# A change to a kernel

A Trainium2 kernel in raw Bass. Each change is traced through the code before it is run; then its result is given, and at the end why.

## The inputs

From the reference program:

~~~python
kernel_name = 'mk_decoder_preln_d1_seqx_r8_b1c0e4'
~~~

The reference program's inputs, by name, type and shape:

~~~text
x: float32 [16, 128, 256]
ctx_2048: float32 [16, 128, 256]
L0_attn_W_qkv: float32 [256, 768]
L0_attn_b_qkv: float32 [768]
L0_attn_W_out: float32 [256, 256]
L0_attn_b_out: float32 [256]
L0_xattn_Wh: float32 [2, 128, 128]
L0_xattn_wg_w: float32 [256, 256]
L0_xattn_wo_w: float32 [256, 256]
L0_xattn_gn_gamma: float32 [256]
L0_xattn_gn_beta: float32 [256]
L0_ffn_W_up: float32 [256, 256]
L0_ffn_W_down: float32 [256, 256]
L0_ffn_W_gate: float32 [8, 256]
L0_ffn_W_expert: float32 [256, 256]
~~~

## The kernel

This version passes the check below. Parts that the changes do not touch are left out, as marked.

~~~python
from contextlib import ExitStack
import concourse.bass as bass
from concourse import mybir
ALU = mybir.AluOpType
ACT = mybir.ActivationFunctionType
F32 = mybir.dt.float32
F32R = mybir.dt.float32r
BF16 = mybir.dt.bfloat16
AX_X = mybir.AxisListType.X
P = 128
LN_EPS = 1e-5
GN_EPS = 1e-3
WINDOW = 64
HEADS = 16
DH = 16
ATT_SCALE = float(DH) ** -0.5
def kernel_body(nc, x, ctx_in, first_in, w_qkv, const_in, weights_in, mask_in, out):
    B, S, D = x.shape
    KT = D // P
    TPC = 2
    NC = B // TPC
    TOK = TPC * P
    NW = S // WINDOW
    PAIRS = HEADS // 2
    ROWS = 2 * DH
    VW = DH + 1
    NU = P // ROWS
    W2 = KT * D
    E = weights_in.shape[1] // KT - 6 * D
    W_EX = KT * (D + E)
    STEPS = NC - 2
    IN_PASS = 2
    PART = (3 * W2 + W_EX) // STEPS
    assert S == P and D == 2 * P and NW == 2 and PART * STEPS == 3 * W2 + W_EX
    with ExitStack() as ctx:
        def sb(name, shape, dt=F32):
            return ctx.enter_context(nc.sbuf_tensor(name, shape, dt))
        def pb(name):
            return ctx.enter_context(nc.psum_tensor(name, [P, 512], F32))
        def sem(name):
            return ctx.enter_context(nc.semaphore(name))
        def pair(name, shape):
            return sb(name + "_hi", shape, F32R), sb(name + "_lo", shape, F32R)
# ... lines 44 to 84 left out
        def norm_set(m):
            return tuple(sb(f"{n}{m}", [P, TPC, w] if w else [P, TPC]) for n, w in
                         (("bn", 6), ("mv", 2), ("ve", 0), ("rs", 0), ("neg_mean", 0), ("shift", 0)))
# ... lines 88 to 97 left out
        def third_of(buffer, n, r):
            return buffer[:, :, :].rearrange("p a b -> p (a b)")[:, n * 2 * D:(n + 1) * 2 * D].rearrange(
                "p (a b) -> p a b", a=r)
        def sixth_of(n, r):
            return w_raw[:, n * 2 * D:(n + 1) * 2 * D].rearrange("p (a b) -> p a b", a=r)
# ... lines 103 to 112 left out
        def v_pair(c):
            if c < 3:
                return v_split[c][0][:, :, :], v_split[c][1][:, :, :]
            if c < 6:
                hi, lo = ((0, 1), (2, 3), (4, 5))[c - 3]
                return third_of(wqkv[hi // 3], hi % 3, KT), third_of(wqkv[lo // 3], lo % 3, KT)
            return wout if c == 6 else (x2nT_0[0][:, :, :], x2nT_0[1][:, :, :])
        def x1nT_of(c):
            if c == NC - 1:
                parts = x1nT_last
            elif c == NC - 2:
                parts = hT
            else:
                parts = x1nT_sets[max(0, c - IN_PASS)]
            return parts[0][:, :, :], parts[1][:, :, :]
# ... lines 128 to 139 left out
        def part_of(packed, first, width):
            return tuple(p.rearrange("p a b -> p (a b)")[:, first:first + KT * width]
                         .rearrange("p (k n) -> p k n", k=KT) for p in (packed[0][:, :, :], packed[1][:, :, :]))
# ... lines 143 to 160 left out
        x1nT_ps, w_ps, qp_ps, vx_ps, sc_ps = map(sem, "x1nT_ps w_ps qp_ps vx_ps sc_ps".split())
        s_ps, pT_ps, pv_ps = map(sem, "s_ps pT_ps pv_ps".split())
        k_sb, q_sb, vt_sb, x1_sb, w_sb, qp_sb, va_sb = map(
            sem, "k_sb q_sb vt_sb x1_sb w_sb qp_sb va_sb".split())
        kp_ps, kp_sb, xf_sb = map(sem, "kp_ps kp_sb xf_sb".split())
        hT_hi, hT_lo, attT_hi, attT_lo, x1nT_hi, x1nT_lo = map(
            sem, "hT_hi hT_lo attT_hi attT_lo x1nT_hi x1nT_lo".split())
        max_sb, sub_sb, exp_sb, pT_sb, rsum_sb, att_sb = map(sem, "max_sb sub_sb exp_sb pT_sb rsum_sb att_sb".split())
        kh_dma, vh_dma = map(sem, "kh_dma vh_dma".split())
# ... lines 170 to 186 left out
        def tiles(ap):
            return ap.rearrange("p (t d) -> p t d", t=TPC)
        def halves(bank, n=512):
            return bank[:, 0:n].rearrange("p (k n) -> p k n", k=KT)
        def gate(engine, c, k, done):
            engine.tensor_tensor(z_full[c % 2][:, k, :], yT[c % 2][:, k, :], wT_all[:, k, c, :],
                                 ALU.mult).then_inc(done, 1)
        def z_lo(engine, c, done):
            engine.tensor_tensor(zT[c % 2][1], z_full[c % 2], zT[c % 2][0].bitcast(F32),
                                 ALU.subtract).then_inc(done, 1)
        VALUE_ORDER = (0, 1, 2, 3, 4, 7, 5, 6)
        SPLIT_ORDER = (0, 1, 2, 4, 7, 5, 3, 6)
        O_BANKS = (o_bank, g_bank[1])
        WAKE = 21
        FILL = 5
# ... lines 202 to 206 left out
            def load_wqkv(m, landed):
                at = slice(m * D, (m + 1) * D)
                sp.dma_start(wqkv_raw[:, :, at], w_dram[:, :, at]).then_inc(landed, 16)
# ... lines 210 to 218 left out
            def spread_keys(c):
                sp.wait_ge(k_sb, c + 1)
                sp.wait_ge(s_ps, c)
                for n in range(P // DH):
                    rows = slice(DH * n, DH * n + DH)
                    sp.dma_start(k_two[rows, :, n % 2, :], kT[rows, :, :]).then_inc(kh_dma, 16)
            def spread_values(c):
                sp.wait_ge(vt_sb, c + 1)
                if c > 0:
                    sp.wait_ge(pv_ps, TPC * c)
                for w in range(NW):
                    for h in range(2):
                        sp.dma_start(v_pairs[WINDOW * h:WINDOW * (h + 1), :, w, h, :, :],
                                     v_tok[WINDOW * w:WINDOW * (w + 1), h, :, :, :]).then_inc(vh_dma, 16)
# ... lines 233 to 260 left out
            def rsqrt(c, mv, ve, rs, ag, pe, ps, eps):
                pool.wait_ge(ag, TPC * (c + 1))
                pool.tensor_tensor(ve[:, :], mv[:, :, 1], eps[:, :], ALU.add).then_inc(pe, 1)
                pool.wait_ge(pe, c + 1)
                pool.tensor_tensor(rs[:, :], ve[:, :], minus_half[:, :], ALU.pow).then_inc(ps, 1)
            def norm1(c):
                rsqrt(c, mv1, ve1, rs1, ag1, pe1, ps1, ln_eps)
                if c < 2:
                    return
                pool.tensor_tensor(neg1[:, :], mv1[:, :, 0], minus_one[:, :], ALU.mult).then_inc(nm1, 1)
                pool.wait_ge(ps1, c + 1)
                pool.wait_ge(nm1, c - 1)
                pool.wait_ge(hT_ps, c)
                for t in range(TPC):
                    pool.tensor_scalar(hn[:, t, :], x_all[:, c, t * D:(t + 1) * D], neg1[:, t:t + 1], rs1[:, t:t + 1],
                                       ALU.add, ALU.mult).then_inc(hn_sb, 1)
            def add_bias(c):
                pool.wait_ge(hn_sb, TPC * (c + 1))
                for t in range(TPC):
                    xt = x_all[:, c, t * D:(t + 1) * D]
                    pool.tensor_tensor(xt, xt, bout_sb, ALU.add).then_inc(xb_sb, 1)
            def split_later(s):
                pool.wait_ge(ld_w, 16)
                raw = w_raw[:, 2 * W2:].rearrange("p (a b) -> p a b", b=PART)[:, s, :]
                pool.tensor_copy(later[0][:, s, :], raw).then_inc(later_hi, 1)
                pool.wait_ge(later_hi, s + 1)
                pool.tensor_tensor(later[1][:, s, :], raw, later[0][:, s, :].bitcast(F32),
                                   ALU.subtract).then_inc(later_lo, 1)
            pool.memset(v_tok[:, :, :, :, DH:VW], 1.0).then_inc(pool_const, 1)
            pool.memset(v_pairs[:, :, :, :, :, :], 0.0).then_inc(pool_const, 1)
            norm1(0)
            norm1(1)
            pool.wait_ge(ld_const, 16)
            for t in range(TPC):
                pool.tensor_copy(bv_two[:, t * D:(t + 1) * D], bv_sb).then_inc(bv_twice, 1)
            pool.wait_ge(ld_wag, 16)
            def split_wag(m):
                raw = w_raw[:, m * W2:(m + 1) * W2].rearrange("p (k n) -> p k n", k=KT)
                pool.tensor_copy(wag[0][:, m], raw).then_inc(wag_hi, 1)
                pool.wait_ge(wag_hi, m + 1)
                pool.tensor_tensor(wag[1][:, m], raw, wag[0][:, m].bitcast(F32), ALU.subtract).then_inc(wag_lo, 1)
            split_wag(0)
            split_wag(1)
            add_bias(0)
            add_bias(1)
            def attention(i):
                if i == 0:
                    norm1(2)
                    add_bias(2)
                else:
                    rsqrt(i - 1, mv2, ve2, rs2, ag2, pe2, ps2, ln_eps)
                if i == 0:
                    pool.wait_ge(gram_sb_done, 1)
                    pool.tensor_copy(gram[0][:, :, :], gram_sb[:, :, :]).then_inc(gram_hi, 1)
                    pool.wait_ge(gram_hi, 1)
                    pool.tensor_tensor(gram[1][:, :, :], gram_sb[:, :, :], gram[0][:, :, :].bitcast(F32),
                                       ALU.subtract).then_inc(gram_lo, 1)
                if i + 3 < NC:
                    norm1(i + 3)
                    add_bias(i + 3)
                if i < STEPS:
                    split_later(i)
            for i in range(NC - 1):
                attention(i)
            def norm2(c):
                rsqrt(c, mv2, ve2, rs2, ag2, pe2, ps2, ln_eps)
            def scale_and_shift(c, tensors, nm, pe, ps, sh, eps):
                _, mv, ve, rs, neg_mean, shift = tensors[c % 2]
                pool.tensor_tensor(ve[:, :], mv[:, :, 1], eps[:, :], ALU.add).then_inc(pe, 1)
                pool.tensor_tensor(neg_mean[:, :], mv[:, :, 0], minus_one[:, :], ALU.mult).then_inc(nm, 1)
                pool.wait_ge(pe, c + 1)
                pool.tensor_tensor(rs[:, :], ve[:, :], minus_half[:, :], ALU.pow).then_inc(ps, 1)
                pool.wait_ge(nm, c + 1)
                pool.wait_ge(ps, c + 1)
                pool.tensor_tensor(shift[:, :], neg_mean[:, :], rs[:, :], ALU.mult).then_inc(sh, 1)
            def norm3(c):
                scale_and_shift(c, norm_o, nm3, pe3, ps3, sh3, gn_eps)
            def norm4(c):
                scale_and_shift(c, norm_x2, nm4, pe4, ps4, sh4, ln_eps)
            def add_moe(c):
                pool.tensor_tensor(x_all[:, c, :], x_all[:, c, :], moe.rearrange("p t d -> p (t d)"),
                                   ALU.add).then_inc(out_sb, 1)
            norm2(6)
            norm2(7)
            pool.wait_ge(ag3, 2)
            norm3(0)
            pool.wait_ge(ag3, 4)
            norm3(1)
            pool.wait_ge(ag3, 6)
            norm3(2)
            pool.wait_ge(ag3, 8)
            norm3(3)
            pool.wait_ge(ag3, 10)
            norm3(4)
            pool.wait_ge(yT_sb, 5)
            gate(pool, 2, 0, z0p_sb)
            pool.wait_ge(ag4, 2)
            norm4(0)
            pool.wait_ge(ag3, 12)
            norm3(5)
            pool.wait_ge(zTd_lo, 2)
            pool.wait_ge(zT_hi, 3)
            z_lo(pool, 2, zTp_lo)
            pool.wait_ge(zT_hi, 4)
            z_lo(pool, 3, zTp_lo)
            pool.wait_ge(ag4, 4)
            norm4(1)
            pool.wait_ge(yT_sb, 9)
            pool.wait_ge(zTp_lo, 1)
            gate(pool, 4, 0, z0p_sb)
            pool.wait_ge(ag4, 6)
            norm4(2)
            pool.wait_ge(ag3, 14)
            norm3(6)
            pool.wait_ge(ag4, 8)
            norm4(3)
            pool.wait_ge(dn_sb, 1)
            pool.wait_ge(moe_sb, 2)
            add_moe(0)
            pool.wait_ge(zT_hi, 5)
            z_lo(pool, 4, zTp_lo)
            pool.wait_ge(moe_sb, 4)
            pool.wait_ge(dn_sb, 2)
            add_moe(1)
            pool.wait_ge(ag3, 16)
            norm3(7)
            pool.wait_ge(zT_hi, 7)
            z_lo(pool, 6, zTp_lo)
            pool.wait_ge(ag4, 10)
            norm4(4)
            pool.wait_ge(dn_sb, 3)
            pool.wait_ge(moe_sb, 6)
            add_moe(2)
            pool.wait_ge(ag4, 12)
            norm4(5)
            pool.wait_ge(moe_sb, 8)
            pool.wait_ge(dn_sb, 4)
            add_moe(3)
            pool.wait_ge(ag4, 14)
            norm4(6)
            pool.wait_ge(moe_sb, 10)
            pool.wait_ge(dn_sb, 5)
            add_moe(4)
            pool.wait_ge(ag4, 16)
            norm4(7)
            pool.wait_ge(dn_sb, 6)
            pool.wait_ge(moe_sb, 12)
            add_moe(5)
        @block.scalar
        def _(act):
            act.dma_start(first_sb[:, :], first_in).then_inc(ld_first, 16)
            act.dma_start(mask_sb[:, :], mask_in).then_inc(ld_mask, 16)
            def copy_out(bank, dst, done):
                act.activation(dst, halves(bank), ACT.Copy).then_inc(done, 1)
            def hT_out(c, bank):
                act.wait_ge(hT_ps, c + 1)
                copy_out(bank, hT[0][:, :, :], hT_hi)
            def k_out(c, bank):
                act.wait_ge(k_ps, c + 1)
                for k in range(KT):
                    last = act.activation(kT[:, k, :], halves(bank)[:, k, :], ACT.Identity,
                                          bias=bqk_sb[:, KT + k:KT + k + 1])
                last.then_inc(k_sb, 1)
            def q_out(c, bank):
                act.wait_ge(q_ps, c + 1)
                for k in range(KT):
                    last = act.activation(qT[:, k, :], halves(bank)[:, k, :], ACT.Identity,
                                          bias=bqk_sb[:, k:k + 1])
                last.then_inc(q_sb, 1)
            def exps(i, j):
                act.wait_ge(sub_sb, NU * i + j + 1)
                p = probs[j]
                act.activation(p[:, :, :, :], p[:, :, :, :], ACT.Exp, scale=ATT_SCALE).then_inc(exp_sb, 1)
            def lay_mask(i, j):
                act.wait_ge(pT_sb, NU * i + j + 1)
                act.activation(u_bank[j][:, :], mask_full[:, :], ACT.Copy).then_inc(mask_laid, 1)
            def probsT_out(i, j):
                act.wait_ge(pT_ps, NU * i + j + 1)
                act.activation(probsT[j][:, :], u_bank[j][:, :], ACT.Copy).then_inc(pT_sb, 1)
            def gate_out(c, bank):
                act.activation(wT_all[:, :, c, :], halves(bank), ACT.Relu).then_inc(w_sb, 1)
            def early_values(c, bank):
                act.wait_ge(vx_ps, c + 1)
                copy_out(bank, v_early[c][:, :, :], va_sb)
            def whole_hi(c, copied):
                act.wait_ge(va_sb, copied)
                whole = v_early[c][:, :, :] if c < len(v_early) else v_all[:, c, :, :]
                act.activation(v_pair(c)[0], whole, ACT.Copy).then_inc(vs_hi, 1)
            def bank_hi(c, bank):
                act.wait_ge(vx_ps, VALUE_ORDER.index(c) + 1)
                act.activation(v_pair(c)[0], halves(bank), ACT.Copy).then_inc(vs_hi, 1)
            def attention(i):
                if 2 <= i < 2 + len(v_early):
                    whole_hi(i - 2, i - 1)
                exps(i, 0)
                k_out(i + 1, g_bank[0])
                exps(i, 1)
                probsT_out(i, 0)
                exps(i, 2)
                q_out(i + 1, g_bank[0])
                probsT_out(i, 1)
                exps(i, 3)
                probsT_out(i, 2)
                probsT_out(i, 3)
                if i + 2 < NC:
                    hT_out(i + 2, u_bank[0])
                if i == 0:
                    act.wait_ge(gram_ps, 1)
                    act.activation(gram_sb[:, :, :], halves(c_bank, KT * P), ACT.Copy).then_inc(gram_sb_done, 1)
                else:
                    act.wait_ge(x1nT_ps, i)
                    copy_out(u_bank[1], x1nT_of(i - 1)[0], x1nT_hi)
                if i < 2:
                    early_values(2 * i, g_bank[0])
                lay_mask(i, 2)
                lay_mask(i, 3)
                if i + 2 < NC:
                    act.wait_ge(hT_lo, i + 3)
                lay_mask(i, 0)
                if i > 0:
                    act.wait_ge(x1nT_lo, i)
                lay_mask(i, 1)
                gated = 0 < i <= IN_PASS
                if gated:
                    act.wait_ge(w_ps, i)
                    gate_out(i - 1, g_bank[0])
                if i > IN_PASS:
                    act.wait_ge(qp_ps, i)
                    copy_out(g_bank[0], qpT[:, :, :], qp_sb)
                if i == 0:
                    early_values(1, g_bank[0])
                act.wait_ge(attT_ps, i + 1)
                copy_out(o_bank, attT[0][:, :, :], attT_hi)
                if gated:
                    act.wait_ge(qp_ps, i)
                    copy_out(g_bank[1], qpT[:, :, :], qp_sb)
            act.wait_ge(zeros_set, 1)
            act.activation(exp_warm[:, :], zeros[:, 0:1], ACT.Exp)
            def wqkv_part(m, landed):
                at = slice(m * D, (m + 1) * D)
                act.wait_ge(landed, 16)
                act.activation(wqkv[0][:, :, at], wqkv_raw[:, :, at], ACT.Copy).then_inc(wqkv_hi, 1)
            wqkv_part(1, ld_wk)
            wqkv_part(0, ld_wq)
            act.wait_ge(mask_ps, 1)
            act.activation(mask_full[:, :], c_bank[:, :], ACT.Copy).then_inc(mask_full_sb, 1)
            act.wait_ge(mask_full_sb, 1)
            hT_out(0, g_bank[0])
            wqkv_part(2, ld_wv)
            act.wait_ge(ld_first, 16)
            k_out(0, g_bank[1])
            act.wait_ge(k_sb, 1)
            act.wait_ge(parity_set, 1)
            act.activation(k_two[:, :, 1, :], kT[:, :, :], ACT.Copy, scale=parity[:, 1:2]).then_inc(first_keys, 1)
            q_out(0, g_bank[0])
            hT_out(1, g_bank[1])
            for i in range(NC - 1):
                attention(i)
            def y_out(c, k, bank):
                act.activation(yT[c % 2][:, k, :], halves(bank)[:, k, :], ACT.Identity, scale=gb_sb[:, k:k + 1],
                               bias=gb_sb[:, KT + k:KT + k + 1]).then_inc(yT_sb, 1)
            def x2n_out(c, t, done):
                rs, shift = norm_x2[c % 2][3], norm_x2[c % 2][5]
                act.activation(x2n[c % 2][:, t, :], x_all[:, c, t * D:(t + 1) * D], ACT.Identity,
                               scale=rs[:, t:t + 1], bias=shift[:, t:t + 1]).then_inc(done, 1)
            def on_out(c, bank):
                rs, shift = norm_o[c % 2][3], norm_o[c % 2][5]
                for t in range(TPC):
                    act.activation(on[c % 2][:, t, :], bank[:, t * D:(t + 1) * D], ACT.Identity,
                                   scale=rs[:, t:t + 1], bias=shift[:, t:t + 1]).then_inc(on_sb, 1)
            def z_hi(c):
                act.activation(zT[c % 2][0], z_full[c % 2], ACT.Copy).then_inc(zT_hi, 1)
            def u_hi(c, bank):
                act.activation(uT[c % 2][0], halves(bank), ACT.Relu).then_inc(uT_hi, 1)
            def exp_out(c):
                act.activation(esec[c % 2][:, :], ldiff[c % 2][:, :], ACT.Exp).then_inc(es_sb, 1)
            def moe_out(c, banks):
                for t, bank in enumerate(banks):
                    act.activation(moe[:, t, :], bank[:, 0:D], ACT.Copy,
                                   scale=rw[c % 2][:, t:t + 1]).then_inc(moe_sb, 1)
            def attT_half(t, bank):
                act.wait_ge(attT_ps, NC + t)
                act.activation(attT[0][:, :, t * P:(t + 1) * P], halves(bank)[:, :, t * P:(t + 1) * P],
                               ACT.Copy).then_inc(attT_hi, 1)
            act.wait_ge(kp_ps, 1)
            copy_out(g_bank[0], kT[:, :, :], kp_sb)
            exps(NC - 1, 0)
            exps(NC - 1, 1)
            probsT_out(NC - 1, 0)
            act.wait_ge(vx_ps, 4)
            copy_out(o_bank, v_all[:, 3, :, :], va_sb)
            exps(NC - 1, 2)
            probsT_out(NC - 1, 1)
            bank_hi(4, g_bank[0])
            exps(NC - 1, 3)
            probsT_out(NC - 1, 2)
            probsT_out(NC - 1, 3)
            bank_hi(7, o_bank)
            attT_half(0, g_bank[0])
            act.wait_ge(x1nT_ps, 7)
            copy_out(u_bank[2], x1nT_of(6)[0], x1nT_hi)
            attT_half(1, u_bank[0])
            bank_hi(5, u_bank[3])
            whole_hi(3, 4)
            act.wait_ge(qp_ps, 7)
            act.wait_ge(sc_ps, 6)
            copy_out(u_bank[1], qpT[:, :, :], qp_sb)
            act.wait_ge(w_ps, 3)
            gate_out(2, g_bank[0])
            act.wait_ge(x1nT_ps, 8)
            copy_out(u_bank[2], x1nT_full, xf_sb)
            act.wait_ge(xf_sb, 1)
            act.activation(x1nT_of(7)[0], x1nT_full, ACT.Copy).then_inc(x1nT_hi, 1)
            act.wait_ge(y_ps, 9)
            bank_hi(6, u_bank[3])
            act.wait_ge(w_ps, 4)
            gate_out(3, u_bank[0])
            act.wait_ge(w_ps, 5)
            gate_out(4, g_bank[0])
            act.wait_ge(sh3, 1)
            on_out(0, o_bank)
            act.wait_ge(w_ps, 6)
            gate_out(5, u_bank[3])
            act.wait_ge(sh3, 2)
            on_out(1, u_bank[1])
            act.wait_ge(yT_ps, 1)
            y_out(0, 0, u_bank[2])
            y_out(0, 1, u_bank[2])
            act.wait_ge(w_ps, 7)
            gate_out(6, u_bank[0])
            act.wait_ge(z1_sb, 1)
            act.wait_ge(o_ps, 4)
            z_hi(0)
            act.wait_ge(sh3, 3)
            on_out(2, c_bank)
            act.wait_ge(yT_ps, 2)
            y_out(1, 0, u_bank[2])
            y_out(1, 1, u_bank[2])
            act.wait_ge(sh3, 4)
            on_out(3, o_bank)
            act.wait_ge(w_ps, 8)
            gate_out(7, u_bank[3])
            act.wait_ge(yT_ps, 3)
            y_out(2, 0, u_bank[2])
            y_out(2, 1, u_bank[2])
            act.wait_ge(sh3, 5)
            on_out(4, g_bank[0])
            act.wait_ge(z1_sb, 2)
            act.wait_ge(o_ps, 5)
            z_hi(1)
            act.wait_ge(z1_sb, 3)
            act.wait_ge(z0p_sb, 1)
            z_hi(2)
            act.wait_ge(yT_ps, 4)
            y_out(3, 0, u_bank[2])
            y_out(3, 1, u_bank[2])
            act.wait_ge(sh4, 1)
            x2n_out(0, 0, x2n0_sb)
            act.wait_ge(z1_sb, 4)
            act.wait_ge(z_ps, 2)
            z_hi(3)
            act.wait_ge(x2nT_ps, 1)
            copy_out(u_bank[3], x2nT[0][0], x2nT_hi)
            act.wait_ge(sh3, 6)
            on_out(5, u_bank[1])
            y_out(4, 0, u_bank[2])
            y_out(4, 1, u_bank[2])
            act.wait_ge(up_ps, 1)
            u_hi(0, u_bank[0])
            act.wait_ge(sh4, 2)
            x2n_out(1, 0, x2n0_sb)
            x2n_out(1, 1, x2na_sb)
            act.wait_ge(yT_ps, 6)
            y_out(5, 0, u_bank[2])
            act.wait_ge(x2nT_ps, 2)
            copy_out(u_bank[3], x2nT[1][0], x2nT_hi)
            act.wait_ge(ld_sb, 1)
            exp_out(0)
            act.wait_ge(sh4, 3)
            x2n_out(2, 0, x2n0_sb)
            act.wait_ge(sh3, 7)
# ... lines 642 to 728 left out
        def _(dve):
            def norm_stats(src, bn, mv, ag):
                for t in range(TPC):
                    dve.bn_stats(bn[:, t, :], src(t))
                dve.drain()
                for t in range(TPC):
                    dve.bn_aggr(mv[:, t, :], bn[:, t, :]).then_inc(ag, 1)
            def normalize(c, src, dst, mv, rs, ps, done):
                dve.wait_ge(ps, c + 1)
                for t in range(TPC):
                    dve.tensor_scalar(dst[:, t, :], src(t), mv[:, t, 0:1], rs[:, t:t + 1],
                                      ALU.subtract, ALU.mult).then_inc(done, 1)
            def x_tile(c):
                return lambda t: x_all[:, c, t * D:(t + 1) * D]
            def lo_of(bank, parts, done):
                dve.tensor_tensor(parts[1][:, :, :], halves(bank), parts[0][:, :, :].bitcast(F32),
                                  ALU.subtract).then_inc(done, 1)
            def hT_split(c, bank):
                dve.wait_ge(hT_hi, c + 1)
                lo_of(bank, hT, hT_lo)
            def soften(i, j):
                bank = u_bank[j][:, :].rearrange("p (g k) -> p g k", k=WINDOW)
                if j == 0:
                    dve.wait_ge(s_ps, i + 1)
                dve.tensor_reduce(rowmax[:, j, :], bank, AX_X, ALU.max).then_inc(max_sb, 1)
                dve.wait_ge(max_sb, NU * i + j + 1)
                dve.tensor_tensor(probs[j][:, :, :, :].rearrange("p u h k -> p (u h) k"), bank,
                                  rowmax[:, j, :].unsqueeze(2).broadcast_to([P, TPC * KT * 2, WINDOW]),
                                  ALU.subtract).then_inc(sub_sb, 1)
# ... lines 758 to 768 left out
            def att_out(i, t, bank):
                o = bank[:, 0:HEADS * VW].rearrange("p (h v) -> p h v", v=VW)
                dve.reciprocal(rsum[:, t, :], o[:, :, DH]).then_inc(rsum_sb, 1)
                dve.wait_ge(rsum_sb, TPC * i + t + 1)
                dve.tensor_tensor(att[:, t, :].rearrange("p (h d) -> p h d", d=DH), o[:, :, 0:DH],
                                  rsum[:, t, :].unsqueeze(2).broadcast_to([P, HEADS, DH]),
                                  ALU.mult).then_inc(att_sb, 1)
            def values_lo(c, whole):
                hi, lo = v_pair(c)
                dve.wait_ge(vs_hi, SPLIT_ORDER.index(c) + 1)
                dve.tensor_tensor(lo, whole, hi.bitcast(F32), ALU.subtract).then_inc(vs_lo, 1)
            def norm1_stats(c):
                if c == 0:
                    dve.wait_ge(ld_x0, 16)
                norm_stats(x_tile(c), bn1, mv1, ag1)
            def norm2(c):
                normalize(c, x_tile(c), x1n, mv2, rs2, ps2, x1n_sb)
            def norm2_stats(c):
                dve.wait_ge(x1_sb, c + 1)
                norm_stats(x_tile(c), bn2, mv2, ag2)
            def add_attention(c, bank):
                dve.wait_ge(y_ps, c + 1)
                dve.wait_ge(xb_sb, TPC * (c + 1))
                dve.tensor_tensor(x_all[:, c, :], bank[:, :], x_all[:, c, :], ALU.add).then_inc(x1_sb, 1)
            def attention(i):
                for j in range(3):
                    soften(i, j)
                if i == 0:
                    dve.wait_ge(ld_x2, 16)
                    norm1_stats(2)
                else:
                    add_attention(i - 1, g_bank[1])
                    norm2_stats(i - 1)
                soften(i, 3)
                if i > 0:
                    norm2(i - 1)
                v_out(i + 1, g_bank[1])
                if 2 <= i < 2 + len(v_early):
                    values_lo(i - 2, v_early[i - 2][:, :, :])
                if i + 2 < NC:
                    hT_split(i + 2, u_bank[0])
                if i > 0:
                    dve.wait_ge(x1nT_hi, i)
                    lo_of(u_bank[1], x1nT_of(i - 1), x1nT_lo)
                for t in range(TPC):
                    dve.wait_ge(pv_ps, TPC * i + t + 1)
                    att_out(i, t, O_BANKS[t])
                if i == 0:
                    dve.wait_ge(ld_x, 16)
                if i + 3 < NC:
                    norm1_stats(i + 3)
                dve.wait_ge(attT_hi, i + 1)
                lo_of(o_bank, attT, attT_lo)
            def norm1(c):
                normalize(c, x_tile(c), hn, mv1, rs1, ps1, hn_sb)
            def wqkv_part(n, m, landed):
                at = slice(m * D, (m + 1) * D)
                dve.wait_ge(landed, 16)
                dve.wait_ge(wqkv_hi, n + 1)
                dve.tensor_tensor(wqkv[1][:, :, at], wqkv_raw[:, :, at], wqkv[0][:, :, at].bitcast(F32),
                                  ALU.subtract).then_inc(wqkv_lo, 1)
# ... lines 830 to 851 left out
            def o_stats(c, bank):
                norm_stats(lambda t: bank[:, t * D:(t + 1) * D], norm_o[c % 2][0], norm_o[c % 2][1], ag3)
            def x2_out(c, bank):
                dve.tensor_tensor(x_all[:, c, :], bank[:, :], x_all[:, c, :], ALU.add).then_inc(x2_sb, 1)
            def x2_stats(c):
                norm_stats(x_tile(c), norm_x2[c % 2][0], norm_x2[c % 2][1], ag4)
            def x2n_out(c, t, done):
                mv, rs = norm_x2[c % 2][1], norm_x2[c % 2][3]
                dve.tensor_scalar(x2n[c % 2][:, t, :], x_all[:, c, t * D:(t + 1) * D], mv[:, t, 0:1], rs[:, t:t + 1],
                                  ALU.subtract, ALU.mult).then_inc(done, 1)
            def u_lo(c, bank):
                dve.scalar_tensor_tensor(out=uT[c % 2][1], in0=halves(bank), scalar=0.0, in1=uT[c % 2][0].bitcast(F32),
                                         op0=ALU.max, op1=ALU.subtract).then_inc(uT_lo, 1)
            def route(c, banks):
                for t, bank in enumerate(banks):
                    dve.max(top[c % 2][:, t, :], bank[:, D:D + E]).then_inc(top_sb, 1)
                dve.wait_ge(top_sb, TPC * (c + 1))
                dve.tensor_tensor(ldiff[c % 2][:, :], top[c % 2][:, :, 1], top[c % 2][:, :, 0],
                                  ALU.subtract).then_inc(ld_sb, 1)
# ... lines 871 to 881 left out
            def add_down(c, bank):
                dve.tensor_tensor(x_all[:, c, :], bank[:, :], x_all[:, c, :], ALU.add).then_inc(dn_sb, 1)
            def add_experts(c, banks):
                for t, bank in enumerate(banks):
                    xt = x_all[:, c, t * D:(t + 1) * D]
                    last = dve.scalar_tensor_tensor(out=xt, in0=bank[:, 0:D], scalar=rw[c % 2][:, t:t + 1], in1=xt,
                                                    op0=ALU.mult, op1=ALU.add)
                last.then_inc(em_sb, 1)
            def add_last_down(t, bank):
                xt = x_all[:, NC - 1, t * D:(t + 1) * D]
                dve.tensor_tensor(xt, bank[:, 0:D], xt, ALU.add).then_inc(last_sb, 1)
            def attT_lo_half(t, bank):
                at = slice(t * P, (t + 1) * P)
                dve.wait_ge(attT_hi, NC + t)
                dve.tensor_tensor(attT[1][:, :, at], halves(bank)[:, :, at], attT[0][:, :, at].bitcast(F32),
                                  ALU.subtract).then_inc(attT_lo, 1)
            def add_half(t, bank):
                xt = x_all[:, NC - 1, t * D:(t + 1) * D]
                dve.wait_ge(y_ps, NC + t)
                dve.wait_ge(xb_sb, TPC * NC)
                dve.tensor_tensor(xt, bank[:, 0:D], xt, ALU.add).then_inc(x1_sb, 1)
            def stats_half(t):
                dve.wait_ge(x1_sb, NC + t)
                dve.bn_stats(bn2[:, t, :], x_all[:, NC - 1, t * D:(t + 1) * D])
# ... lines 906 to 1083 left out
            dve.wait_ge(uT_hi, 6)
            u_lo(5, u_bank[0])
            dve.wait_ge(ex_ps, 6)
            route(5, (u_bank[1], g_bank[0]))
            dve.wait_ge(es_sb, 6)
            weigh(5)
            dve.wait_ge(x2nT_hi, 7)
            lo_of(u_bank[3], x2nT[0], x2nT_lo)
            dve.wait_ge(dn_ps, 6)
            add_down(5, c_bank)
            dve.wait_ge(sh4, 8)
            x2n_out(7, 1, x2nd_sb)
            dve.wait_ge(uT_hi, 7)
            u_lo(6, u_bank[0])
            dve.wait_ge(x2nT_hi, 8)
            lo_of(u_bank[3], x2nT[1], x2nT_lo)
            dve.wait_ge(ex_ps, 7)
            route(6, (u_bank[1], g_bank[0]))
            dve.wait_ge(es_sb, 7)
            weigh(6)
            dve.wait_ge(rw_sb, 7)
            add_experts(6, (u_bank[1], g_bank[0]))
            dve.wait_ge(ex_ps, 8)
            route(7, (g_bank[1], u_bank[2]))
            dve.wait_ge(es_sb, 8)
            weigh(7)
            dve.wait_ge(uT_hi, 8)
            u_lo(7, u_bank[0])
            dve.wait_ge(rw_sb, 8)
            add_experts(7, (g_bank[1], u_bank[2]))
            dve.wait_ge(dn_ps, 7)
            dve.wait_ge(em_sb, 1)
            add_down(6, o_bank)
            dve.wait_ge(em_sb, 2)
            for t, bank in enumerate((c_bank, u_bank[3])):
                dve.wait_ge(dn_ps, NC + t)
                add_last_down(t, bank)
        @block.tensor
        def _(pe):
            def turn(bank, src, done):
                for k in range(KT):
                    for t in range(TPC):
                        last = pe.matmul(bank[:, k * TOK + t * P:k * TOK + t * P + P],
                                         src[:, t, k * P:(k + 1) * P], ident, start=(k == t == 0), stop=True,
                                         is_transpose=True, skip_group_check=True)
                last.then_inc(done, 1)
            def features(bank, w, col, srcT, done, lo=None, of=range(KT)):
                for wn, sn in ((0, 0), (1, 0), (0, 1)):
                    if sn == 1 and lo is not None:
                        pe.wait_ge(*lo)
                    for f in of:
                        for k in range(KT):
                            last = pe.matmul(bank[:, f * TOK:(f + 1) * TOK],
                                             w[wn][:, k, col + f * P:col + (f + 1) * P], srcT[sn][:, k, :],
                                             start=(f == wn == sn == k == 0), stop=(sn == 1 and k == KT - 1),
                                             skip_group_check=True)
                if f == KT - 1:
                    last.then_inc(done, 1)
            def tokens(banks, srcT, w, width, col, done, lo=None, of=range(TPC)):
                for sn, wn in ((0, 0), (0, 1), (1, 0)):
                    if sn == 1 and lo is not None:
                        pe.wait_ge(*lo)
                    for t in of:
                        bank, at = banks[t]
                        for k in range(KT):
                            last = pe.matmul(bank[:, at:at + width], srcT[sn][:, k, t * P:(t + 1) * P],
                                             w[wn][:, k, col:col + width], start=(at == sn == wn == k == 0),
                                             stop=(sn == 1 and k == KT - 1), skip_group_check=True)
                last.then_inc(done, 1)
            def both(bank):
                return (bank, 0), (bank, D)
            def mask_product(bank):
                return pe.matmul(bank[:, :], mask_sel, mask.unsqueeze(1).broadcast_to([P, 512 // WINDOW, WINDOW]),
                                 start=True, stop=False, skip_group_check=True)
            def scores(i):
                if i > 0:
                    pe.wait_ge(mask_laid, NU * i)
                    pe.wait_ge(kh_dma, 16 * (P // DH) * i)
                else:
                    pe.wait_ge(first_keys, 2)
                pe.wait_ge(q_sb, i + 1)
                for t in range(TPC):
                    for k in range(KT):
                        for j in range(NU):
                            rows = slice(ROWS * j, ROWS * (j + 1))
                            for w in range(NW):
                                at = t * P + w * WINDOW
                                last = pe.matmul(
                                    u_bank[j][WINDOW * w:WINDOW * (w + 1), (t * KT + k) * P:(t * KT + k + 1) * P],
                                    qT[rows, k, at:at + WINDOW], k_two[rows, k, :, at:at + WINDOW],
                                    start=False, stop=True, skip_group_check=True)
                last.then_inc(s_ps, 1)
            def turn_probs(i, j):
                pe.wait_ge(exp_sb, NU * i + j + 1)
                for u in range(TPC * KT):
                    last = pe.matmul(u_bank[j][:, u * P:(u + 1) * P],
                                     probs[j][:, u, :, :].rearrange("p h k -> p (h k)"), ident,
                                     start=(u == 0), stop=True, is_transpose=True, skip_group_check=True)
                last.then_inc(pT_ps, 1)
            def values_wait(i):
                pe.wait_ge(pT_sb, NU * (i + 1))
                pe.wait_ge(vh_dma, 16 * 2 * NW * (i + 1))
            def values(i, t, bank):
                for j in range(NU):
                    for k in range(KT):
                        pair = k * NU + j
                        for w in range(NW):
                            at = (t * KT + k) * P + WINDOW * w
                            last = pe.matmul(
                                bank[WINDOW * w:WINDOW * (w + 1), pair * 2 * VW:(pair + 1) * 2 * VW],
                                probsT[j][:, at:at + WINDOW], v_pairs[:, t, w, :, pair, :],
                                start=True, stop=True)
                last.then_inc(pv_ps, 1)
            def attention_turn(bank, i=NC - 1):
                for t in range(TPC):
                    pe.wait_ge(att_sb, TPC * i + t + 1)
                    for k in range(KT):
                        mm = pe.transpose(bank[:, k * TOK + t * P:k * TOK + t * P + P],
                                          att[:, t, k * P:(k + 1) * P], ident)
                mm.then_inc(attT_ps, 1)
            def attention_half(t, bank):
                pe.wait_ge(att_sb, TPC * (NC - 1) + t + 1)
                for k in range(KT):
                    mm = pe.transpose(bank[:, k * TOK + t * P:k * TOK + t * P + P], att[:, t, k * P:(k + 1) * P], ident)
                mm.then_inc(attT_ps, 1)
            def cross_queries(c, bank, lo=None):
                srcT = x1nT_of(c)
                for gn, xn in ((0, 0), (1, 0), (0, 1)):
                    if xn == 1 and lo is not None:
                        pe.wait_ge(*lo)
                    for h in range(KT):
                        last = pe.matmul(bank[:, h * TOK:(h + 1) * TOK], gram[gn][:, h, :], srcT[xn][:, h, :],
                                         start=(gn == xn == h == 0), stop=(xn == 1), skip_group_check=True)
                last.then_inc(qp_ps, 1)
            def cross_keys(bank):
                for h in range(KT):
                    last = pe.matmul(bank[:, h * TOK:(h + 1) * TOK], gram_sb[:, h, :], v_all[:, NC - 1, h, :],
                                     start=True, stop=True)
                last.then_inc(kp_ps, 1)
            def cross_products(c, left, right):
                for t in range(TPC):
                    for h in range(KT):
                        last = pe.matmul(c_bank[:, h * P:(h + 1) * P], left[:, h, t * P:(t + 1) * P],
                                         right[:, h, t * P:(t + 1) * P], start=(c == t == h == 0), stop=True,
                                         skip_group_check=True)
                last.then_inc(sc_ps, 1)
            def cross_scores(c):
                pe.wait_ge(qp_sb, c + 1)
                if c == 0:
                    pe.wait_ge(gram_sb_done, 1)
                if c == 3:
                    pe.wait_ge(ld_ctx, 16)
                cross_products(c, v_all[:, c], qpT)
            def last_cross_scores():
                cross_products(NC - 1, kT, x1nT_full)
            def cross_values(c, bank):
                for h in range(KT):
                    for t in range(TPC):
                        last = pe.matmul(bank[:, h * TOK + t * P:h * TOK + (t + 1) * P],
                                         v_all[:, c, h, t * P:(t + 1) * P], wh_sb[:, h, :], start=True, stop=True)
                last.then_inc(vx_ps, 1)
            def split_lo(c):
                pe.wait_ge(vs_lo, SPLIT_ORDER.index(c) + 1)
            def cross_out(c, bank):
                v = v_pair(c)
                split_lo(c)
                for an, vn in ((0, 0), (0, 1), (1, 0)):
                    if c == 0 and an == 1:
                        pe.wait_ge(aT_lo, 1)
                    for h in range(KT):
                        mm = pe.matmul(bank[:, :].rearrange("p (t h e) -> p t h e", t=TPC, h=KT)[:, :, h, :],
                                       aT[an][:, h, :], v[vn][:, h, :], start=(an == vn == h == 0), stop=(an == 1),
                                       skip_group_check=True)
                mm.then_inc(o_ps, 1)
            def stay_awake(products, bank=c_bank):
                for _ in range(products):
                    pe.matmul(bank[:, 0:KT * P], zeros[:, 0:P], zeros[:, 0:KT * P], start=True, stop=True,
                              skip_group_check=True)
            def attention(i):
                scores(i)
                if i > 1:
                    cross_scores(i - 2)
                pe.wait_ge(hT_hi, i + 2)
                if i == 1:
                    pe.wait_ge(va_sb, 2)
                if 1 < i <= IN_PASS + 1:
                    pe.wait_ge(w_sb, i - 1)
                features(g_bank[0], wqkv, D, hT, k_ps, (hT_lo, i + 2))
                if i == 0:
                    pe.wait_ge(ld_const, 16)
                    pe.wait_ge(mask_full_sb, 1)
                    for h in range(KT):
                        mm = pe.matmul(c_bank[:, h * P:(h + 1) * P], whT_sb[:, h, :], whT_sb[:, h, :],
                                       start=True, stop=True)
                    mm.then_inc(gram_ps, 1)
                if i > 0:
                    pe.wait_ge(wag_lo, 1)
                    pe.wait_ge(attT_hi, i)
                    if i > 1:
                        pe.wait_ge(qp_sb, i - 1)
                    tokens(both(g_bank[1]), attT, wout, D, 0, y_ps, (attT_lo, i))
                turn_probs(i, 0)
                pe.wait_ge(k_sb, i + 2)
                features(g_bank[0], wqkv, 0, hT, q_ps)
                turn_probs(i, 1)
                if i > 0:
                    pe.wait_ge(x1_sb, i)
                tokens(both(g_bank[1]), hT, wqkv, D, 2 * D, v_ps)
                if i < 2:
                    pe.wait_ge(q_sb, i + 2)
                    if i == 0:
                        pe.wait_ge(ld_ctx0, 16)
                    cross_values(2 * i, g_bank[0])
                turn_probs(i, 2)
                turn_probs(i, 3)
                if i + 2 < NC:
                    pe.wait_ge(hn_sb, TPC * (i + 3))
                    pe.wait_ge(pT_sb, NU * i + 1)
                    turn(u_bank[0], hn, hT_ps)
                if i > 0:
                    pe.wait_ge(pT_sb, NU * i + 2)
                    pe.wait_ge(x1n_sb, TPC * i)
                    turn(u_bank[1], x1n, x1nT_ps)
                values_wait(i)
                values(i, 0, O_BANKS[0])
                pe.wait_ge(vt_sb, i + 2)
                values(i, 1, O_BANKS[1])
                gated = 0 < i <= IN_PASS
                if i == 1:
                    pe.wait_ge(va_sb, 3)
                if i == 0:
                    pe.wait_ge(va_sb, 1)
                    cross_values(1, g_bank[0])
                if gated:
                    pe.wait_ge(wag_lo, 2)
                    pe.wait_ge(q_sb, i + 2)
                    pe.wait_ge(x1nT_hi, i)
                    features(g_bank[0], wg, 0, x1nT_of(i - 1), w_ps, (x1nT_lo, i))
                if i > IN_PASS:
                    pe.wait_ge(q_sb, i + 2)
                    pe.wait_ge(x1nT_hi, i)
                    cross_queries(i - 1, g_bank[0], (x1nT_lo, i))
                attention_turn(o_bank, i)
                if gated:
                    if i == 1:
                        pe.wait_ge(gram_lo, 1)
                    cross_queries(i - 1, g_bank[1])
            pe.wait_ge(zeros_set, 1)
            stay_awake(WAKE)
            pe.wait_ge(ld_mask, 16)
            mask_product(c_bank).then_inc(mask_ps, 1)
            for j in range(NU):
                mask_product(u_bank[j])
            pe.wait_ge(ld_first, 16)
            pe.wait_ge(hn_sb, TPC)
            turn(g_bank[0], hn, hT_ps)
            stay_awake(FILL, o_bank)
            pe.wait_ge(wqkv_hi, 1)
            pe.wait_ge(wqkv_lo, 1)
            pe.wait_ge(hT_hi, 1)
            features(g_bank[1], wqkv, D, hT, k_ps, (hT_lo, 1))
            pe.wait_ge(wqkv_lo, 2)
            features(g_bank[0], wqkv, 0, hT, q_ps)
            pe.wait_ge(wqkv_lo, 3)
            tokens(both(o_bank), hT, wqkv, D, 2 * D, v_ps)
            pe.wait_ge(hn_sb, 2 * TPC)
            pe.wait_ge(k_sb, 1)
            turn(g_bank[1], hn, hT_ps)
            for i in range(NC - 1):
                attention(i)
            scores(NC - 1)
            pe.wait_ge(qp_sb, 6)
            cross_keys(g_bank[0])
            pe.wait_ge(attT_hi, 7)
            tokens(both(g_bank[1]), attT, wout, D, 0, y_ps, (attT_lo, 7))
            turn_probs(NC - 1, 0)
            cross_values(3, o_bank)
            turn_probs(NC - 1, 1)
            pe.wait_ge(kp_sb, 1)
            cross_values(4, g_bank[0])
            cross_scores(5)
            turn_probs(NC - 1, 2)
            turn_probs(NC - 1, 3)
            pe.wait_ge(va_sb, 4)
            cross_values(7, o_bank)
            pe.wait_ge(pT_sb, 32)
            pe.wait_ge(vh_dma, 16 * 2 * NW * NC)
            values(NC - 1, 0, u_bank[1])
            pe.wait_ge(x1_sb, 7)
            values(NC - 1, 1, g_bank[1])
            split_lo(4)
            attention_half(0, g_bank[0])
            pe.wait_ge(x1n_sb, 14)
            turn(u_bank[2], x1n, x1nT_ps)
            cross_values(5, u_bank[3])
            attention_half(1, u_bank[0])
            split_lo(7)
            pe.wait_ge(attT_hi, 8)
            tokens([(o_bank, 0)], attT, wout, D, 0, y_ps, (attT_lo, 8), of=(0,))
            pe.wait_ge(attT_hi, 9)
            tokens([(o_bank, 0), (g_bank[1], 0)], attT, wout, D, 0, y_ps, (attT_lo, 9), of=(1,))
            pe.wait_ge(x1nT_hi, 7)
            cross_queries(6, u_bank[1], (x1nT_lo, 7))
            features(g_bank[0], wg, 0, x1nT_of(2), w_ps)
            cross_scores(6)
            pe.wait_ge(x1n_sb, 16)
            turn(u_bank[2], x1n, x1nT_ps)
            split_lo(5)
            cross_values(6, u_bank[3])
            pe.wait_ge(xf_sb, 1)
            last_cross_scores()
            features(u_bank[0], wg, 0, x1nT_of(3), w_ps)
            pe.wait_ge(aT_hi, 1)
            pe.wait_ge(x1_sb, 8)
            cross_out(0, o_bank)
            cross_out(1, u_bank[1])
            pe.wait_ge(w_sb, 3)
            features(g_bank[0], wg, 0, x1nT_of(4), w_ps)
            split_lo(6)
            features(u_bank[3], wg, 0, x1nT_of(5), w_ps)
            cross_out(2, c_bank)
            pe.wait_ge(on_sb, 2)
            turn(u_bank[2], on[0], yT_ps)
            cross_out(3, o_bank)
            pe.wait_ge(w_sb, 4)
            features(u_bank[0], wg, 0, x1nT_of(6), w_ps)
            pe.wait_ge(yT_sb, 2)
            turn(u_bank[2], on[1], yT_ps)
            pe.wait_ge(w_sb, 5)
            cross_out(4, g_bank[0])
            pe.wait_ge(zT_hi, 1)
            pe.wait_ge(later_lo, STEPS)
            pe.wait_ge(x1_sb, 9)
            tokens(both(g_bank[1]), zT[0], wo, D, 0, z_ps, (zTd_lo, 1))
            pe.wait_ge(w_sb, 6)
            pe.wait_ge(x1nT_lo, 8)
            features(u_bank[3], wg, 0, x1nT_of(7), w_ps)
            pe.wait_ge(yT_sb, 4)
            turn(u_bank[2], on[0], yT_ps)
            cross_out(5, u_bank[1])
            cross_out(6, c_bank)
            pe.wait_ge(yT_sb, 6)
            turn(u_bank[2], on[1], yT_ps)
            cross_out(7, o_bank)
            pe.wait_ge(zT_hi, 2)
            tokens(both(g_bank[1]), zT[1], wo, D, 0, z_ps, (zTd_lo, 2))
            pe.wait_ge(yT_sb, 8)
            turn(u_bank[2], on[0], yT_ps)
            pe.wait_ge(x2n0_sb, 1)
            pe.wait_ge(x2nd_sb, 1)
            turn(u_bank[3], x2n[0], x2nT_ps)
            pe.wait_ge(x2_sb, 2)
            tokens(both(g_bank[1]), zT[0], wo, D, 0, z_ps, (zTp_lo, 1))
            pe.wait_ge(x2nT_hi, 1)
            features(u_bank[0], wup, 0, x2nT[0], up_ps, (x2nT_lo, 1))
            pe.wait_ge(on_sb, 12)
            tokens([(g_bank[0], 0), (u_bank[1], 0)], x2nT[0], wex, D + E, 0, ex_ps)
            pe.wait_ge(yT_sb, 10)
            turn(u_bank[2], on[1], yT_ps)
            pe.wait_ge(x2na_sb, 1)
            turn(u_bank[3], x2n[1], x2nT_ps)
            pe.wait_ge(x2_sb, 3)
            tokens(both(g_bank[1]), zT[1], wo, D, 0, z_ps, (zTp_lo, 2))
            pe.wait_ge(x2nT_hi, 2)
            pe.wait_ge(uT_lo, 1)
            features(u_bank[0], wup, 0, x2nT[1], up_ps, (x2nT_lo, 2))
            pe.wait_ge(on_sb, 14)
            tokens(both(c_bank), uT[0], wdn, D, 0, dn_ps, (uT_lo, 1))
            pe.wait_ge(x2na_sb, 2)
            turn(u_bank[3], x2n[0], x2nT_ps)
            pe.wait_ge(moe_sb, 2)
            tokens([(u_bank[1], 0), (g_bank[0], 0)], x2nT[1], wex, D + E, 0, ex_ps)
            pe.wait_ge(dn_sb, 1)
            tokens(both(c_bank), uT[1], wdn, D, 0, dn_ps, (uT_lo, 2))
            pe.wait_ge(yT_sb, 12)
            turn(u_bank[2], on[0], yT_ps)
            pe.wait_ge(x2na_sb, 3)
            turn(u_bank[3], x2n[1], x2nT_ps)
            features(u_bank[0], wup, 0, x2nT[0], up_ps, (x2nT_lo, 3))
            pe.wait_ge(moe_sb, 4)
            tokens([(u_bank[1], 0), (g_bank[0], 0)], x2nT[0], wex, D + E, 0, ex_ps)
            tokens(both(g_bank[1]), zT[0], wo, D, 0, z_ps, (zTp_lo, 3))
            pe.wait_ge(uT_lo, 3)
            features(u_bank[0], wup, 0, x2nT[1], up_ps, (x2nT_lo, 4))
            pe.wait_ge(on_sb, 16)
            turn(u_bank[2], on[1], yT_ps)
            tokens(both(c_bank), uT[0], wdn, D, 0, dn_ps, (uT_lo, 3))
            pe.wait_ge(x2_sb, 5)
            tokens(both(g_bank[1]), zT[1], wo, D, 0, z_ps, (zTd_lo, 3))
            pe.wait_ge(moe_sb, 6)
            tokens([(u_bank[1], 0), (g_bank[0], 0)], x2nT[1], wex, D + E, 0, ex_ps)
            pe.wait_ge(x2nd_sb, 2)
            pe.wait_ge(x2n0_sb, 5)
            turn(u_bank[3], x2n[0], x2nT_ps)
            tokens(both(c_bank), uT[1], wdn, D, 0, dn_ps, (uT_lo, 4))
# ... lines 1479 to 1511 left out
def kernel(**inputs):
# ... lines 1513 to 1534 left out
    def by_half(w):
        return w.reshape(kt, P, -1).transpose(1, 0, 2).reshape(P, -1)
    def columns(v):
        return v.reshape(-1, P).T
    def rows(v):
        return np.broadcast_to(v, (P, v.size))
# ... lines 1541 to 1559 left out
    args = [nc.dram_tensor(n, v.shape, _mybir.dt.from_np(v.dtype), kind="ExternalInput").ap()
            for n, v in arrays.items()]
    args.append(nc.dram_tensor("out_0_dram", a["x"].shape, _mybir.dt.from_np(a["x"].dtype),
# ... lines 1563 to 1567 left out
~~~

## The check

Each version is built for the chip and then run in the instruction-level simulator with its race detector on. The run must end, and the outputs must be finite and agree with the reference within bounds. A version can fail by a data race, a semaphore race, a deadlock, NaN or inf, wrong values, a read of memory that it has not written, or a refusal by the build. The simulator fills memory that was never written with NaN and refuses most reads of bytes that still belong to an earlier tile.

## Change 1, to the kernel above

~~~diff
--- before.py
+++ after.py
@@ -455,9 +455,12 @@
                 exps(i, 0)
                 k_out(i + 1, g_bank[0])
                 exps(i, 1)
-                probsT_out(i, 0)
+                if i == 0:
+                    probsT_out(i, 0)
                 exps(i, 2)
                 q_out(i + 1, g_bank[0])
+                if i > 0:
+                    probsT_out(i, 0)
                 probsT_out(i, 1)
                 exps(i, 3)
                 probsT_out(i, 2)
@@ -1261,9 +1264,9 @@
                               skip_group_check=True)
             def attention(i):
                 scores(i)
+                pe.wait_ge(hT_hi, i + 2)
                 if i > 1:
-                    cross_scores(i - 2)
-                pe.wait_ge(hT_hi, i + 2)
+                    pe.wait_ge(qp_sb, i - 1)
                 if i == 1:
                     pe.wait_ge(va_sb, 2)
                 if 1 < i <= IN_PASS + 1:
@@ -1282,9 +1285,12 @@
                     if i > 1:
                         pe.wait_ge(qp_sb, i - 1)
                     tokens(both(g_bank[1]), attT, wout, D, 0, y_ps, (attT_lo, i))
-                turn_probs(i, 0)
+                if i == 0:
+                    turn_probs(i, 0)
                 pe.wait_ge(k_sb, i + 2)
                 features(g_bank[0], wqkv, 0, hT, q_ps)
+                if i > 0:
+                    turn_probs(i, 0)
                 turn_probs(i, 1)
                 if i > 0:
                     pe.wait_ge(x1_sb, i)
@@ -1295,6 +1301,8 @@
                         pe.wait_ge(ld_ctx0, 16)
                     cross_values(2 * i, g_bank[0])
                 turn_probs(i, 2)
+                if i > 1:
+                    cross_scores(i - 2)
                 turn_probs(i, 3)
                 if i + 2 < NC:
                     pe.wait_ge(hn_sb, TPC * (i + 3))
~~~

### Trace

1. The hunks, in order.
 - ACT `attention(i)`: for i > 0, `probsT_out(i, 0)` moves from before `exps(i, 2)` to after `q_out(i + 1, g_bank[0])`. It touches `u_bank[0]`, `probsT[0]`, pT_ps and pT_sb.
 - PE, first: `cross_scores(i - 2)` leaves the head, and `wait_ge(qp_sb, i - 1)` stands there after the hT_hi wait.
 - PE, second: for i > 0, `turn_probs(i, 0)` moves behind the query `features` into g_bank[0].
 - PE, third: `cross_scores(i - 2)` returns between `turn_probs(i, 2)` and `turn_probs(i, 3)`. It touches c_bank, qpT, v_all and sc_ps.

2. ACT and PE at i = 0. Both keep the old order, `probsT_out(0, 0)` before `exps(0, 2)` and `turn_probs(0, 0)` before the queries. The conditions agree, so trip 0 is unchanged.

3. Can i = 1 block? PE runs scores(1), keys (k_ps 3), the output product (y_ps 1), then waits k_sb 3. ACT needs only sub_sb 5 for `exps(1, 0)`, then k_ps 3, and gives k_sb 3. PE then issues the queries (q_ps 3). ACT does `exps(1, 1)` and `exps(1, 2)`, needing sub_sb 6 and 7; DVE produces these in `for j in range(3): soften(i, j)` from s_ps 2 alone. `q_out(2)` then finds q_ps 3. PE's `turn_probs(1, 0)` and `(1, 1)` need exp_sb 5 and 6, both issued before `q_out`. `cross_values(2)` waits q_sb 3, which no longer stands behind a probability copy. No cycle here.

4. Does `exps(i, 3)` close a loop? Its sub_sb comes after DVE's `add_attention(i - 1, g_bank[1])`, which needs y_ps i. PE issues that product before any moved line. ACT also passes `probsT_out(i, 0)` and `(i, 1)`, needing pT_ps 4i+1 and 4i+2. PE reaches those after q_ps, exp_sb and, for the second, nothing further. The v product waits x1_sb i, from DVE. The chain ends.

5. Counters. exp_sb, pT_ps and pT_sb are still raised in the order j = 0, 1, 2, 3 on both sides. At i = 3, pT_ps 13 to 16 and pT_sb 13 to 16 mean the same tiles as before, so `pe.wait_ge(pT_sb, NU * i + 1)` before the hT transpose still proves `u_bank[0]` copied.

6. Does the late `turn_probs(i, 0)` meet other users of `u_bank[0]` or `probsT[0]`? exp_sb 4i+1 follows sub_sb, so DVE has finished that bank. `probsT[0]` was last read by `values(i - 1, ...)`, earlier on PE; the Trainium skill's TensorE page says MATMULs start and complete in program order, so pT_ps proves those reads ended. For `probs[0]`, DVE's next write waits s_ps i+2, incremented by a later PE matmul. Covered.

7. Do the queries lose an order by no longer following `turn_probs(i, 0)`? They overwrite g_bank[0], whose reader is `k_out(i + 1)`; the unchanged `pe.wait_ge(k_sb, i + 2)` covers it. qT is rewritten only after q_ps, behind scores(i) on PE.

8. Which waits left with `cross_scores` at the head? qp_sb c+1 = i-1, gram_sb_done at i = 2 and ld_ctx at i = 5. The key product overwrites g_bank[0], last read for i-1 > 2 by ACT's `copy_out(g_bank[0], qpT...)`. The new qp_sb i-1 wait (1 at i = 2, 3 at i = 4, 5 at i = 6) closes precisely that for i-1 > 2. The gate reads on trips 1 and 2 are closed by `pe.wait_ge(w_sb, i - 1)`. The other two waits guard cross operands and move with the call.

9. Might qpT be overwritten before the late read? ACT rewrites it in trip i after qp_ps i, which `cross_queries(i - 1)` raises after `cross_scores(i - 2)` on the same PE queue. In-order completion protects i = 2 (g_bank[1] path), i = 3 and i = 6 alike. The tail's sixth, c = 5, awaits qp_sb 6.

10. c_bank: gram was read out before gram_sb_done 1, still awaited at c = 0. `start=(c == t == h == 0)` clears its bits once; the PSUM page confines a zero region to its own bank, so the transposes into `u_bank[2]` and `u_bank[3]` around it do not disturb the sums. v_all[:, 3] is rewritten after vx_ps 4, behind c = 3 on PE. sc_ps still reaches 6 at cross_scores(5).

11. v_out is left out; it reads g_bank[1], whose order against the v product is unchanged.

12. No new operand, buffer or engine appears. The riskiest access is the key product into g_bank[0] without the cross scores ahead of it, and `pe.wait_ge(qp_sb, i - 1)` closes it. The forecast is a pass.

Verdict before the run: it passes the check (chance of passing: 94 in 100).

### Result

The version passed the check.

## Why change 1 passed

A near version failed with a data race:

~~~text
PsumBankConflict: PSUM bank conflict (core 0): PE WRITE(g_bank0) and the earlier Activation READ(g_bank0) both use PSUM bank 5, partitions 0-31, and nothing orders them: the earlier instruction is Activation instruction #99 and engine PE is only synchronized with Activation instructions through #98.
Prior Instruction I-731 : ACT Activation wait:S[qp_ps]>=3 out=[dt.float32@qpT_set:[[512, 128], [1, 512]]] in=[dt.float32@g_bank0_set:[[512, 128], [1, 512]], 0, 1, 0] func=ActivationFunctionType.Copy  update:S[qp_sb]++1
[cut]
~~~

From that version to this one:

~~~diff
--- before.py
+++ after.py
@@ -1266,4 +1266,6 @@
                 scores(i)
                 pe.wait_ge(hT_hi, i + 2)
+                if i > 1:
+                    pe.wait_ge(qp_sb, i - 1)
                 if i == 1:
                     pe.wait_ge(va_sb, 2)
~~~

The place most easily broken is the key product into `g_bank[0]` at the start of trips 4 to 6. On trips with i > 2, ACT's last read of that bank is `copy_out(g_bank[0], qpT[:, :, :], qp_sb)`. In the kernel before the change, `cross_scores(i - 2)` stood ahead of the product and its `pe.wait_ge(qp_sb, c + 1)` ordered the two, though it was written for qpT. With the call moved behind `turn_probs(i, 2)`, the new `pe.wait_ge(qp_sb, i - 1)` keeps that order.

The near version lacks it. Its message names an ACT read of g_bank0 into qpT with `S[qp_ps]>=3`, the copy of trip 3, and PE synchronized only through #98. Likely #98 is `lay_mask(3, 1)`, just before that copy and covered by `pe.wait_ge(mask_laid, NU * i)`, 16 at trip 4. The PE write is likely trip 4's key product, since the next qp_sb wait stands after it.

Rule, from the message and the PSUM page: two engines on one bank and quadrant must be ordered. On trips 1 and 2 ACT last reads the bank through `gate_out`, which `pe.wait_ge(w_sb, i - 1)` covers at trips 2 and 3. Trips 5 and 6 of the near version: not shown.

On a chip. No chip run of this version is shown, and a pass in the simulator leaves that open.

The trace in hindsight. The forecast was right. Step 8 decided it: it listed the wait that left with `cross_scores`, found the g_bank[0] reader for i-1 > 2, and gave 1, 3 and 5 at trips 2, 4 and 6, which recount correctly. The near run confirms step 8 at trip 4. The pass settles, in the simulator, the doubts on deadlock in steps 3 and 4 and on qpT and c_bank in steps 9 and 10. Step 11 rests partly on left-out v_out.

To carry over. When a call that holds a semaphore wait is moved later on its queue, list every bank write it used to precede and check that each still has a wait on that bank's last reader, even if the wait was written for another buffer.
